# A change to a kernel

A Trainium2 kernel in raw Bass. Each change is traced through the code before it is run; then its result is given, and at the end why.

## The inputs

The reference program's inputs, by name, type and shape:

~~~text
x: float32 [4, 256, 256]
ctx_1024: float32 [4, 256, 128]
L0_xattn_in_proj_w: float32 [256, 128]
L0_xattn_conv_w: float32 [256, 4]
L0_xattn_conv_b: float32 [256]
L0_xattn_x_proj_w: float32 [40, 256]
L0_xattn_dt_proj_w: float32 [256, 8]
L0_xattn_dt_proj_b: float32 [256]
L0_xattn_A_log: float32 [256, 16]
L0_xattn_D: float32 [256]
L0_ffn_w_gate: float32 [1024, 256]
L0_ffn_w_up: float32 [1024, 256]
L0_ffn_w_down: float32 [256, 1024]
L1_xattn_in_proj_w: float32 [256, 128]
L1_xattn_conv_w: float32 [256, 1, 4]
L1_xattn_conv_b: float32 [256]
L1_xattn_x_proj_w: float32 [40, 256]
L1_xattn_dt_proj_w: float32 [256, 8]
L1_xattn_dt_proj_b: float32 [256]
L1_xattn_A_log: float32 [256, 16]
L1_xattn_D: float32 [256]
L1_ffn_gate_w: float32 [256, 8]
L1_ffn_w1: float32 [8, 256, 176]
L1_ffn_w3: float32 [8, 256, 176]
L1_ffn_w2: float32 [8, 176, 256]
~~~

## The kernel

This version passes the check below. Parts that the changes do not touch are left out, as marked.

~~~python
import numpy as np
import concourse.bass as bass
from concourse import mybir
from contextlib import ExitStack
P = 128
B, L, DX = 4, 256, 256
TOK = B * L
CH = 512
NB = CH // L
NCH = TOK // CH
TT = CH // P
DM, DI, DS, DR, DC = 128, 256, 16, 8, 4
HV = DI // P
EB = P // DS
# ... lines 15 to 20 left out
NE, EI = 8, 176
MOE = NE * EI
EPS = 1e-5
NPART = 3
PADW = DC - 1 + L
LEAD = 4
NDA, NHB = 5, 9
SUMLAG = 7
def tiles_of(p):
    return HID // P if p < NCH else MOE // P
def first_tile(p):
    return sum(tiles_of(i) for i in range(p))
def schedule():
    at = {}
    def put(slot, *step):
# ... lines 36 to 87 stand in the diff
def bank_uses():
    uses = []
# ... lines 90 to 107 stand in the diff
USE = bank_uses()
def build(nc, x, ctx_t, in_proj_t, channel, x_proj_t, dt_proj_t, a_log, w_gate_t, w_up_t, w_down_t,
          route_w, w1_t, w3_t, w2_t, sel_spread, sel_sum, perm, ident, sel_weight, small, out):
    f32, bf16, u32 = mybir.dt.float32, mybir.dt.bfloat16, mybir.dt.uint32
    ALU, ACT = mybir.AluOpType, mybir.ActivationFunctionType
    ctx = ExitStack()
    with ctx:
        def sb(name, shape, dt=f32):
            return ctx.enter_context(nc.sbuf_tensor(name, shape, dt))
        def sem(name):
            return ctx.enter_context(nc.semaphore(name))
        xs = sb("xs", [P, TOK // P, DX])
        ctxt = sb("ctxt", [P, TOK])
        inp = sb("inp", [P, 2, HV, P])
        chan = sb("chan", [P, 2, HV, 7])
        xpr = sb("xpr", [P, 2, HV, DR + 2 * DS])
# ... lines 124 to 129 left out
        hid = sb("hid", [P, MOE // P, CH])
# ... lines 131 to 135 left out
        sml = sb("sml", [P, NE + TT])
        sels = sb("sels", [NPART * 32, 4, P], bf16)
        selw = sb("selw", [NPART * NE, MOE], bf16)
        aneg = sb("aneg", [P, 2, BP])
        xbc = sb("xbc", [P, 2, HV, 2, EB, DS])
        dperm = sb("dperm", [P, 2, HV, P])
        xpad = sb("xpad", [P, HV, NB, PADW])
        conv = sb("conv", [P, HV, NB, L])
        u = sb("u", [P, 2, HV, CH])
        brep = sb("brep", [P, 2, CH])
# ... lines 146 to 155 stand in the diff
        hst = sb("hst", [P, NHB, CH])
        sz = sb("sz", [P, HV, CH])
        bns = [sb(f"bns{i}", [P, TT, 6]) for i in range(2)]
        mv = [sb(f"mv{i}", [P, TT, 2]) for i in range(2)]
        ve = [sb(f"ve{i}", [P, TT]) for i in range(2)]
        rstd = [sb(f"rstd{i}", [P, TT]) for i in range(2)]
        shift = sb("shift", [P, TT])
        xn = sb("xn", [P, TT, DX])
        xnt = sb("xnt", [P, KX, CH])
        th = sb("th", [P, 2, CH])
        lg = sb("lg", [P, TT, NE])
        top = sb("top", [P, TT, NE])
        tix = sb("tix", [P, TT, NE], u32)
# ... lines 169 to 177 left out
        whb = sb("whb", [P, TT, NPART, NE], bf16)
        wr = sb("wr", [P, TT, 2, NE])
        wprt = sb("wprt", [P, TT, NPART, NE])
        wts = sb("wts", [NPART * NE, CH], bf16)
        def bank(name):
            return ctx.enter_context(nc.psum_tensor(name, [P, CH], f32))
# ... lines 184 to 186 left out
        gen = [bank(f"gen{i}") for i in range(3)]
        in_ctx, in_sel, in_x, in_ffn, in_moe, in_w = (sem(n) for n in (
            "in_ctx", "in_sel", "in_x", "in_ffn", "in_moe", "in_w"))
        consts_made, a_exp, a_made = sem("consts_made"), sem("a_exp"), sem("a_made")
# ... lines 191 to 207 stand in the diff
        block = ctx.enter_context(nc.Block())
        NIN = {"ctx": 5, "sel": 4, "x": 1, "ffn": 3, "moe": 4}
        def full(eng, use):
            b, n = USE[use]
            eng.wait_ge(bank_full[b], n + 1)
            return gen[b]
        def free(ins, use):
            ins.then_inc(bank_read[USE[use][0]], 1)
        def wait_read(eng, use):
            b, n = USE[use]
            eng.wait_ge(bank_read[b], n + 1)
# ... lines 219 to 228 stand in the diff
            for k in range(NPART):
                for s in range(4):
                    sync.dma_start(stack[32 * k:32 * k + 32, h, :, s, :],
                                   parts[32 * s:32 * s + 32, k, :, h, :]).then_inc(stacked[h], 16)
        @block.sync
        def _(sync):
            sync.dma_start(ctxt[:], ctx_t).then_inc(in_ctx, 16)
            sync.dma_start(inp[:], in_proj_t).then_inc(in_ctx, 16)
            sync.dma_start(chan[:], channel).then_inc(in_ctx, 16)
            sync.dma_start(xpr[:], x_proj_t).then_inc(in_ctx, 16)
# ... lines 239 to 243 left out
            sync.dma_start(xs[:], x).then_inc(in_x, 16)
            sync.dma_start(idn[:], ident).then_inc(in_moe, 16)
            sync.dma_start(sml[:], small).then_inc(in_moe, 16)
            sync.dma_start(selw32, sel_weight).then_inc(in_moe, 16)
            sync.dma_start(rw[:], route_w).then_inc(in_moe, 16)
# ... lines 249 to 260 left out
            for c in range(NCH):
                for i in range(2):
                    p = NCH + c
                    wait_read(sync, ("down", p, i))
                    t = TT * c + 2 * i
                    sync.dma_start(out[:, t:t + 2, :], xs[:, t:t + 2, :]).then_inc(stored, 16)
            sync.wait_ge(stored, 16 * 2 * NCH)
        @block.tensor
        def _(pe):
            def claim(use):
                b, n = USE[use]
                if n >= 1:
                    pe.wait_ge(bank_read[b], n)
                return gen[b]
            def done(ins, use):
                ins.then_inc(bank_full[USE[use][0]], 1)
            def project(p):
                lay, c = divmod(p, NCH)
                if p == 0:
                    pe.wait_ge(in_ctx, 16 * NIN["ctx"])
                for h in range(HV):
# ... lines 282 to 300 stand in the diff
                for h in range(HV):
                    ps = claim(("project_dt", p, h))
                    done(nc.tensor.matmul(ps[:], dtp[:, lay, h, :], dtlo[:], start=True, stop=True),
                         ("project_dt", p, h))
            def spread(k, quantity, banks, ready):
# ... lines 306 to 308 left out
                if i == 0:
                    pe.wait_ge(stacked[h], 16 * 4 * NPART * (p + 1))
                nc.tensor.matmul(banks[k % 2][:], sels[:, j, :], stack[:, h, quantity, s, :],
                                 start=True, stop=True).then_inc(ready, 1)
# ... lines 313 to 320 left out
            def sum_batch(m):
# ... lines 322 to 324 left out
                if s == 0:
                    if half >= 1:
                        pe.wait_ge(y_gated, half)
                    if m == 0:
                        pe.wait_ge(consts_made, 2)
# ... lines 330 to 332 left out
                for j in range(4):
                    last = nc.tensor.matmul(yps[32 * j:32 * j + 32, :], sely[:, s, :], hst[:, (4 * m + j) % NHB, :],
                                            start=False, stop=(s == 3), skip_group_check=True)
                last.then_inc(y_summed, 1)
            def turn_y(p):
                if p == 0:
                    pe.wait_ge(in_moe, 16 * NIN["moe"])
                pe.wait_ge(y_gated, 2 * (p + 1))
                for i in range(2):
                    ps = claim(("turn_y", p, i))
                    for t in range(2):
                        for h in range(HV):
                            last = nc.tensor.transpose(ps[:, t * DX + h * P:t * DX + (h + 1) * P],
                                                       sz[:, h, (2 * i + t) * P:(2 * i + t + 1) * P], idn[:])
                    done(last, ("turn_y", p, i))
            def turn_x(p):
                pe.wait_ge(ffn_normed, p + 1)
                for k in range(KX):
                    ps = claim(("turn_x", p, k))
                    for t in range(TT):
                        last = nc.tensor.transpose(ps[:, t * P:(t + 1) * P], xn[:, t, k * P:(k + 1) * P], idn[:])
                    done(last, ("turn_x", p, k))
            def route(p):
                for k in range(KX):
                    wait_read(pe, ("turn_x", p, k))
                ps = claim(("route", p))
                for t in range(TT):
                    for k in range(KX):
                        last = nc.tensor.matmul(ps[:, t * NE:(t + 1) * NE], xnt[:, k, t * P:(t + 1) * P],
                                                rw[:, k, :], start=(k == 0), stop=(k == KX - 1))
                done(last, ("route", p))
            def turn_w(p):
                pe.wait_ge(weights_made, p - NCH + 1)
                ps = claim(("turn_w", p))
                for t in range(TT):
                    last = nc.tensor.transpose(ps[0:NPART * NE, t * P:(t + 1) * P],
                                               wprt[:, t].rearrange("p k e -> p (k e)"), idn[:])
                done(last, ("turn_w", p))
            def gate_or_up(p, t, which):
                if which == "gate" and t == 0:
                    for k in range(KX):
                        wait_read(pe, ("turn_x", p, k))
                    if p == 0:
                        pe.wait_ge(in_ffn, 16 * NIN["ffn"])
# ... lines 377 to 379 left out
                ps = claim((which, p, t))
                for k in range(KX):
                    last = nc.tensor.matmul(ps[:], w[:, k, t * P:(t + 1) * P], xnt[:, k, :],
                                            start=(k == 0), stop=(k == KX - 1))
                done(last, (which, p, t))
            def weight(p, t):
                if t == 0:
                    wait_read(pe, ("turn_w", p))
                ps = claim(("weight", p, t))
                done(nc.tensor.matmul(ps[:], selw[:, t * P:(t + 1) * P], wts[:], start=True, stop=True),
                     ("weight", p, t))
            def down(p, t):
                n = tiles_of(p)
                i, o = divmod(t, 2)
                if o == 0:
                    ps = claim(("down", p, i))
                    wait_hidden(pe, first_tile(p) + n - 1)
                else:
                    ps = gen[USE[("down", p, i)][0]]
                for k in range(n):
                    last = nc.tensor.matmul(ps[:, o * DX:(o + 1) * DX], hid[:, k, t * P:(t + 1) * P],
                                            wc[:, k, :], start=(k == 0), stop=(k == n - 1))
                if o == 1:
                    done(last, ("down", p, i))
            for slot in SLOTS:
# ... lines 405 to 408 left out
                m, r = divmod(slot - SUMLAG, 4)
                if r == 0 and 0 <= m < NBLK // 4:
                    sum_batch(m)
                for kind, p, *at in AT.get(slot, []):
# ... lines 413 to 419 stand in the diff
                        turn_y(p)
                    elif kind == "turn_x":
                        turn_x(p)
                    elif kind == "route":
                        route(p)
                    elif kind == "turn_w":
                        turn_w(p)
                    elif kind == "gate":
# ... lines 428 to 435 stand in the diff
        def _(act):
            steps = [0]
            def then(ins):
                steps[0] += 1
                ins.then_inc(act_step, 1)
                act.wait_ge(act_step, steps[0])
            def pad(p):
                if p == 0:
                    act.wait_ge(zeroed, 1)
# ... lines 445 to 451 stand in the diff
            def conv_silu(p):
                lay = p // NCH
# ... lines 454 to 495 stand in the diff
                    act.wait_ge(a_made, 1)
                    act.wait_ge(zeroed, 2)
                if k >= NDA:
                    act.wait_ge(scanned, k - NDA + 1)
                act.wait_ge(delta_spread, k + 1)
                nc.scalar.activation(da[:, k % NDA, :, 1:], dps[k % 2][:].rearrange("p (b l) -> p b l", b=NB)[:, :, 1:],
                                     ACT.Exp, scale=aneg[:, p // NCH, b:b + 1]).then_inc(decayed, 1)
            def gate_silu(p):
                act.wait_ge(gate_shift, p + 1)
                if p >= 1:
                    full(act, ("turn_y", p - 1, 1))
                for t in range(TT):
                    b, h = divmod(t, HV)
                    nc.scalar.activation(sz[:, h, b * L:(b + 1) * L], xs[:, TT * (p % NCH) + t, :], ACT.Silu,
                                         bias=shift[:, t:t + 1], scale=rstd[0][:, t:t + 1]).then_inc(gate_ready, 1)
            def keep_xt(p):
                for k in range(KX):
                    ps = full(act, ("turn_x", p, k))
                    ins = nc.scalar.activation(xnt[:, k, :], ps[:], ACT.Copy)
                    free(ins, ("turn_x", p, k))
            def tanh(p, t):
                n = first_tile(p) + t
                ps = full(act, ("gate", p, t))
                if n >= 2:
                    wait_hidden(act, n - 2)
                nc.scalar.activation(th[:, n % 2, :], ps[:], ACT.Tanh, scale=0.5).then_inc(tanh_ready, 1)
            act.wait_ge(in_sel, 16 * NIN["sel"])
            nc.scalar.activation(aneg[:], alog[:], ACT.Exp).then_inc(a_exp, 1)
            for slot in SLOTS:
                if 0 <= slot + LEAD < NBLK:
                    decay(slot + LEAD)
                for kind, p, *at in AT.get(slot, []):
                    if kind == "pad":
                        pad(p)
# ... lines 530 to 542 stand in the diff
                        keep_xt(p)
                    elif kind == "tanh":
                        tanh(p, at[0])
                    elif kind == "route_exp":
                        act.wait_ge(routed, p - NCH + 1)
                        nc.scalar.activation(e21[:], d21[:], ACT.Exp).then_inc(route_expd, 1)
                    elif kind == "keep_w":
                        ps = full(act, ("turn_w", p))
                        ins = nc.scalar.activation(wts[:], ps[0:NPART * NE, :], ACT.Copy)
                        free(ins, ("turn_w", p))
        @block.vector
        def _(dve):
            steps = [0]
            def then(ins):
# ... lines 557 to 596 stand in the diff
                if k % BP == 0:
                    wait_read(dve, ("project_bc", p, 0))
                nc.vector.tensor_tensor(ups[k % 2][:], ups[k % 2][:], brep[:, p % 2, :], ALU.mult)\
                    .then_inc(weighted, 1)
            def scan(k):
# ... lines 602 to 605 left out
                nc.vector.tensor_tensor_scan(hst[:, k % NHB, :], da[:, k % NDA].rearrange("p b l -> p (b l)"),
                                             ups[k % 2][:], 0.0, ALU.mult, ALU.add).then_inc(scanned, 1)
            def gate_y(half):
                p, h = divmod(half, HV)
# ... lines 610 to 629 stand in the diff
                                               op0=ALU.mult, op1=ALU.mult).then_inc(gate_shift, 1)
            def add_y(p):
                c = p % NCH
                for i in range(2):
                    ps = full(dve, ("turn_y", p, i))
                    t = TT * c + 2 * i
                    rows = xs[:, t:t + 2, :].rearrange("p a b -> p (a b)")
# ... lines 637 to 648 stand in the diff
                ins.then_inc(ffn_normed, 1)
            def hidden(p, t):
                n = first_tile(p) + t
                dve.wait_ge(tanh_ready, n + 1)
                ps = full(dve, ("gate", p, t))
                ins = nc.vector.scalar_tensor_tensor(out=th[:, n % 2, :], in0=th[:, n % 2, :], scalar=1.0, in1=ps[:],
                                                     op0=ALU.add, op1=ALU.mult)
# ... lines 656 to 670 stand in the diff
                rows = xs[:, t:t + 2, :].rearrange("p a b -> p (a b)")
                ins = nc.vector.tensor_tensor(rows, ps[:], rows, ALU.add)
                free(ins, ("down", p, i))
            def top2(p):
                ps = full(dve, ("route", p))
                ins = nc.vector.tensor_copy(lg[:].rearrange("p t e -> p (t e)"), ps[:, 0:TT * NE])
# ... lines 677 to 684 stand in the diff
                dve.wait_ge(route_expd, p - NCH + 1)
                then(nc.vector.tensor_scalar(s21[:], e21[:], 1.0, None, ALU.add))
                then(nc.vector.reciprocal(p1[:], s21[:]))
                then(nc.vector.tensor_tensor(p2[:], e21[:], p1[:], ALU.mult))
                for t in range(TT):
                    nc.vector.tensor_scalar(m1[:, t, :], sml[:, 0:NE], tif[:, t, 0:1], p1[:, t:t + 1],
                                            ALU.is_equal, ALU.mult)
                    ins = nc.vector.tensor_scalar(m2[:, t, :], sml[:, 0:NE], tif[:, t, 1:2], p2[:, t:t + 1],
                                                  ALU.is_equal, ALU.mult)
                then(ins)
                then(nc.vector.tensor_tensor(wtok[:], m1[:], m2[:], ALU.add))
                left = wtok[:]
                for k in range(NPART):
# ... lines 698 to 702 left out
            nc.vector.memset(xpad[:, :, :, 0:DC - 1], 0.0).then_inc(zeroed, 1)
# ... lines 704 to 711 left out
            ins.then_inc(consts_made, 1)
            dve.wait_ge(in_sel, 16 * NIN["sel"])
            nc.vector.tensor_copy(sels[:], sels32)
            for lay in range(2):
                for h in range(HV):
                    ins = nc.vector.tensor_scalar(dperm[:, lay, h, :], prm[:], chan[:, lay, h, 6:7], None, ALU.mult)
            ins.then_inc(consts_made, 1)
            dve.wait_ge(a_exp, 1)
            nc.vector.tensor_scalar(aneg[:], aneg[:], -1.0, None, ALU.mult).then_inc(a_made, 1)
            for slot in SLOTS:
# ... lines 722 to 726 left out
                if r == 0 and 0 <= half < NBLK // BH:
                    gate_y(half)
                if slot == 0:
# ... lines 730 to 745 stand in the diff
                        add_y(p)
                    elif kind == "ffn_norm":
                        ffn_norm(p)
                    elif kind == "top2":
                        top2(p)
                    elif kind == "route_w":
# ... lines 752 to 757 stand in the diff
        def _(pool):
            def times_c(k):
                p = k // BP
                pool.wait_ge(scanned, k + 1)
                if k % BP == 0:
# ... lines 763 to 781 stand in the diff
    a = {k: np.ascontiguousarray(v) for k, v in inputs.items()}
    f = np.float32
    q = np.arange(P)
    chan_of_q = 32 * (q // 8 % 4) + 8 * (q // 32) + q % 8
    order = np.concatenate([h * P + chan_of_q for h in range(HV)])
    layers = ("L0_xattn_", "L1_xattn_")
    def stacked(name, lay_out):
        return np.stack([lay_out(a[n + name]) for n in layers])
    def rows(w):
        return w[order].reshape(HV, P, -1).transpose(1, 0, 2)
# ... lines 792 to 808 left out
        "route_w": k_tiles(a["L1_ffn_gate_w"]),
# ... lines 810 to 827 left out
~~~

## The check

Each version is built for the chip and then run in the instruction-level simulator with its race detector on. The run must end, and the outputs must be finite and agree with the reference within bounds. A version can fail by a data race, a semaphore race, a deadlock, NaN or inf, wrong values, a read of memory that it has not written, or a refusal by the build. The simulator fills memory that was never written with NaN and refuses most reads of bytes that still belong to an earlier tile. The race detector takes semaphore waits and drains, with what follows from them, as order. Queue order serves between TensorE's matmuls and transposes, except in the row-tile case below; on another engine it does not order a compute instruction's write after an earlier compute instruction's read, whatever the distance. It also counts as data races, when nothing orders them, two engines on one PSUM bank and 32-partition quadrant, reads included; two matmuls from different row tiles of one tiling mode into one bank and quadrant; and two Pool instructions in which different Q7 cores both read or both write the same 16 partitions, the cores being counted from each operand's start partition. A wait on an engine's compute instruction covers its earlier compute instructions. Most reads of SBUF or PSUM bytes last written under another tensor's name are refused, padding included.

## Change 1, to the kernel above

~~~diff
--- before.py
+++ after.py
@@ -36,52 +36,68 @@
         at.setdefault(slot, []).append(step)
     for p in range(NPASS):
         s = BP * (p - 1)
-        put(s + 0, "project", p)
-        put(s + 1, "pad", p)
-        put(s + 2, "conv", p, 0)
-        put(s + 3, "conv", p, 1)
-        put(s + 5, "conv_silu", p)
-        put(s + 6, "project_bc", p)
-        put(s + 7, "keep_bc", p)
-        put(s + 8, "project_dt", p)
-        put(s + 9, "dt_exp", p)
-        put(s + 10, "delta", p)
-        for q in range(2):
-            put(s + 11 + q, "hi", p, q)
-            put(s + 12 + q, "rest", p, q)
-            put(s + 13 + q, "mid", p, q)
-            put(s + 14 + q, "lo", p, q)
+        put(s - 12, "project", p)
+        put(s - 10, "pad", p)
+        for k in range(DC):
+            put(s - 8 + k, "tap", p, k)
+        put(s - 3, "conv_silu", p)
+        for i in range(3):
+            put(s - 1 + i, "project_bc", p, i)
+            put(s + 1 + i, "keep_bc", p, i)
+        put(s + 4, "project_dt", p)
+        put(s + 6, "dt_bias", p)
+        put(s + 7, "dt_abs", p)
+        put(s + 8, "dt_exp", p)
+        put(s + 9, "dt_ln", p)
+        put(s + 11, "round_up", p)
+        for h, k in ((0, s + 12), (1, s + 14)):
+            put(k, "lost", p, h)
+            put(k + 1 + h, "log_sum", p, h)
+            put(k + 2 + 2 * h, "delta", p, h)
+            put(k + 4 + 2 * h, "delta_u", p, h)
+        for (q, h), k in zip(((0, 0), (1, 0), (0, 1), (1, 1)), (s + 15, s + 17, s + 19, s + 21)):
+            put(k, "hi", p, q, h)
+            put(k + 2, "rest", p, q, h)
+            put(k + 3, "mid", p, q, h)
+            put(k + 5, "lo", p, q, h)
         s = BP * p
-        put(s + 3, "gate_stats", p)
-        put(s + 4, "gate_rstd", p)
-        put(s + 5, "gate_shift", p)
-        put(s + 6, "gate_silu", p)
+        put(s + 10, "gate_stats", p)
+        put(s + 11, "gate_aggr", p)
+        put(s + 12, "gate_rstd", p)
+        put(s + 14, "gate_shift", p)
+        put(s + 15, "gate_silu", p)
         s = BP * (p + 1)
-        put(s + 4, "turn_y", p)
-        put(s + 5, "add_y", p)
-        put(s + 6, "ffn_rstd", p)
-        put(s + 7, "ffn_norm", p)
-        put(s + 9, "turn_x", p)
-        put(s + 10, "keep_xt", p)
         moe = p >= NCH
-        if moe:
-            put(s + 11, "route", p)
-            put(s + 12, "top2", p)
-            put(s + 13, "route_exp", p)
-            put(s + 14, "route_w", p)
-            put(s + 15, "turn_w", p)
-            put(s + 16, "keep_w", p)
+        put(s + 7, "turn_y", p)
+        put(s + 8, "add_y", p)
+        put(s + 9, "ffn_stats", p)
+        put(s + 10, "ffn_aggr", p)
+        put(s + 11, "ffn_rstd", p)
+        put(s + 13, "ffn_norm", p)
+        put(s + 14, "turn_x", p)
+        put(s + 15, "keep_xt", p)
         n = tiles_of(p)
         for i in range(2 * n):
-            k = s + (16 + (i * 3) // 4 if moe else 11 + i)
+            k = s + 17 + i
             put(k, "gate" if i % 2 == 0 else "up", p, i // 2)
             put(k + 1, "tanh" if i % 2 == 0 else "hidden", p, i // 2)
-        k = s + (32 if moe else 28)
+        k = s + 17 + 2 * n + 1
+        if moe:
+            put(s + 17, "route", p)
+            put(s + 18, "top2", p)
+            put(s + 20, "route_exp", p)
+            put(s + 22, "route_w", p)
+            put(s + 24, "turn_w", p)
+            put(s + 25, "keep_w", p)
+            for t in range(n):
+                j = s + max(27 + t, 20 + 2 * t)
+                put(j, "weight", p, t)
+                put(j + 1, "weigh", p, t)
+            k = s + 20 + 2 * n
         for t in range(TT):
-            put(k + t, "down", p, t)
-        put(k + TT // 2, "add_down", p, 0)
-        put(k + TT, "add_down", p, 1)
-        put(k + TT, "store", p)
+            put(k + t + t // 2, "down", p, t)
+        put(k + 2, "add_down", p, 0)
+        put(k + 5, "add_down", p, 1)
     return at
 AT = schedule()
 SLOTS = range(min(AT), max(AT) + 1)
@@ -90,18 +106,10 @@
     for slot in SLOTS:
         for step in AT.get(slot, []):
             kind, p = step[0], step[1]
-            if kind in ("project", "project_dt"):
-                uses += [(kind, p, h) for h in range(HV)]
-            elif kind == "project_bc":
-                uses += [(kind, p, i) for i in range(3)]
-            elif kind in ("turn_y", "turn_x"):
-                uses += [(kind, p, h) for h in range(2)]
-            elif kind in ("route", "turn_w", "gate"):
+            if kind in ("project", "project_dt", "turn_y", "turn_x"):
+                uses += [(kind, p, i) for i in range(2)]
+            elif kind in ("project_bc", "route", "turn_w", "gate", "up", "weight"):
                 uses.append(step)
-            elif kind == "up":
-                uses.append(step)
-                if p >= NCH:
-                    uses.append(("weight",) + step[1:])
             elif kind == "down" and step[2] % 2 == 0:
                 uses.append(("down", p, step[2] // 2))
     return {u: (n % 3, n // 3) for n, u in enumerate(uses)}
@@ -146,10 +154,10 @@
         crep = sb("crep", [P, 2, CH])
         dtlo = sb("dtlo", [DR, CH])
         dtv = conv[:].rearrange("p h b l -> p (h b l)")
-        dta = sb("dta", [P, HV * CH])
         dtt = sb("dtt", [P, HV * CH])
         dtl = sb("dtl", [P, HV * CH])
-        val = sb("val", [P, 2, HV * CH])
+        dta = sb("dta", [P, HV * CH])
+        val = sb("val", [P, 2, HV, CH])
         parts = sb("parts", [P, NPART, 2, HV, CH], bf16)
         stack = sb("stack", [NPART * 32, HV, 2, 4, CH], bf16)
         da = sb("da", [P, NDA, NB, L])
@@ -191,17 +199,20 @@
         zeroed = sem("zeroed")
         bank_full = [sem(f"bank_full{i}") for i in range(3)]
         bank_read = [sem(f"bank_read{i}") for i in range(3)]
-        convolved, u_ready = sem("convolved"), sem("u_ready")
-        dt_ready, val_ready = sem("dt_ready"), sem("val_ready")
+        tapped, u_ready = sem("tapped"), sem("u_ready")
+        abs_ready, exp_ready, ln_ready, rounded, lost_ready, log_summed = (sem(n) for n in (
+            "abs_ready", "exp_ready", "ln_ready", "rounded", "lost_ready", "log_summed"))
+        delta_ready, delta_u_ready = sem("delta_ready"), sem("delta_u_ready")
         hi_ready, rest_ready, mid_ready, lo_ready = (sem(n) for n in (
             "hi_ready", "rest_ready", "mid_ready", "lo_ready"))
         stacked = [sem(f"stacked{h}") for h in range(HV)]
         delta_spread, decayed, u_spread, weighted, scanned, c_weighted, y_summed, y_gated = (sem(n) for n in (
             "delta_spread", "decayed", "u_spread", "weighted", "scanned", "c_weighted", "y_summed", "y_gated"))
-        gate_var, gate_rstd, gate_shift, gate_ready = (sem(n) for n in (
-            "gate_var", "gate_rstd", "gate_shift", "gate_ready"))
-        ffn_var, ffn_rstd, ffn_normed, tanh_ready = (sem(n) for n in (
-            "ffn_var", "ffn_rstd", "ffn_normed", "tanh_ready"))
+        stats_made, aggregated, var_ready, rstd_ready = (
+            [sem(f"{n}_{norm}") for norm in ("gate", "ffn")]
+            for n in ("stats_made", "aggregated", "var_ready", "rstd_ready"))
+        gate_shift, gate_ready, ffn_normed, tanh_ready = (sem(n) for n in (
+            "gate_shift", "gate_ready", "ffn_normed", "tanh_ready"))
         routed, route_expd, weights_made = (sem(n) for n in ("routed", "route_expd", "weights_made"))
         stored = sem("stored")
         act_step, dve_step, pool_step = sem("act_step"), sem("dve_step"), sem("pool_step")
@@ -219,10 +230,12 @@
         def wait_hidden(eng, n):
             p = max(i for i in range(NPASS) if first_tile(i) <= n)
             wait_read(eng, ("up" if p < NCH else "weight", p, n - first_tile(p)))
+        def order(p, q, h):
+            return 4 * p + 2 * h + q + 1
         def stack_parts(sync, p, h):
-            sync.wait_ge(hi_ready, 2 * (p + 1))
-            sync.wait_ge(mid_ready, 2 * (p + 1))
-            sync.wait_ge(lo_ready, 2 * (p + 1))
+            sync.wait_ge(hi_ready, order(p, 1, h))
+            sync.wait_ge(mid_ready, order(p, 1, h))
+            sync.wait_ge(lo_ready, order(p, 1, h))
             if p >= 1:
                 sync.wait_ge(delta_spread, BP * (p - 1) + BH * (h + 1))
                 sync.wait_ge(u_spread, BP * (p - 1) + BH * (h + 1))
@@ -282,19 +295,18 @@
                     ps = claim(("project", p, h))
                     done(nc.tensor.matmul(ps[:], inp[:, lay, h, :], ctxt[:, c * CH:(c + 1) * CH],
                                           start=True, stop=True), ("project", p, h))
-            def project_bc(p):
+            def project_bc(p, i):
                 lay = p // NCH
-                pe.wait_ge(u_ready, 2 * (p + 1))
-                if p == 0:
-                    pe.wait_ge(consts_made, 1)
-                for i in range(3):
-                    ps = claim(("project_bc", p, i))
-                    for h in range(HV):
-                        lhs = (xbc[:, lay, h, i].rearrange("p c n -> p (c n)") if i < 2
-                               else xpr[:, lay, h, 0:DR])
-                        o = ps[:] if i < 2 else ps[0:DR, :]
-                        last = nc.tensor.matmul(o, lhs, u[:, p % 2, h, :], start=(h == 0), stop=(h == HV - 1))
-                    done(last, ("project_bc", p, i))
+                if i == 0:
+                    pe.wait_ge(u_ready, 2 * (p + 1))
+                    if p == 0:
+                        pe.wait_ge(consts_made, 1)
+                ps = claim(("project_bc", p, i))
+                for h in range(HV):
+                    lhs = xbc[:, lay, h, i].rearrange("p c n -> p (c n)") if i < 2 else xpr[:, lay, h, 0:DR]
+                    o = ps[:] if i < 2 else ps[0:DR, :]
+                    last = nc.tensor.matmul(o, lhs, u[:, p % 2, h, :], start=(h == 0), stop=(h == HV - 1))
+                done(last, ("project_bc", p, i))
             def project_dt(p):
                 lay = p // NCH
                 wait_read(pe, ("project_bc", p, 2))
@@ -413,7 +425,7 @@
                     if kind == "project":
                         project(p)
                     elif kind == "project_bc":
-                        project_bc(p)
+                        project_bc(p, at[0])
                     elif kind == "project_dt":
                         project_dt(p)
                     elif kind == "turn_y":
@@ -428,8 +440,8 @@
                         gate_or_up(p, at[0], "gate")
                     elif kind == "up":
                         gate_or_up(p, at[0], "up")
-                        if p >= NCH:
-                            weight(p, at[0])
+                    elif kind == "weight":
+                        weight(p, at[0])
                     elif kind == "down":
                         down(p, at[0])
         @block.scalar
@@ -445,7 +457,7 @@
                 for h in range(HV):
                     ps = full(act, ("project", p, h))
                     if p >= 1:
-                        act.wait_ge(convolved, 2 * (p - 1) + h + 1)
+                        act.wait_ge(tapped, DC * HV * p)
                     ins = nc.scalar.activation(xpad[:, h, :, DC - 1:], ps[:].rearrange("p (b l) -> p b l", b=NB),
                                                ACT.Copy)
                     free(ins, ("project", p, h))
@@ -454,42 +466,49 @@
                 if p >= 2:
                     act.wait_ge(y_summed, 8 * (p - 2) + 5)
                 for h in range(HV):
-                    act.wait_ge(convolved, 2 * p + h + 1)
+                    act.wait_ge(tapped, DC * HV * p + HV * (DC - 1) + h + 1)
                     nc.scalar.activation(u[:, p % 2, h, :], conv[:, h].rearrange("p b l -> p (b l)"), ACT.Silu,
                                          bias=chan[:, lay, h, 4:5]).then_inc(u_ready, 1)
-            def keep_bc(p):
-                if p >= 2:
+            def keep_bc(p, i):
+                if p >= 2 and i == 0:
                     act.wait_ge(weighted, BP * (p - 1))
+                if p >= 2 and i == 1:
                     act.wait_ge(c_weighted, BP * (p - 1))
-                for i, dst in enumerate((brep[:, p % 2, :], crep[:, p % 2, :], dtlo[:])):
-                    ps = full(act, ("project_bc", p, i))
-                    ins = nc.scalar.activation(dst, ps[:] if i < 2 else ps[0:DR, :], ACT.Copy)
-                    free(ins, ("project_bc", p, i))
+                ps = full(act, ("project_bc", p, i))
+                dst = (brep[:, p % 2, :], crep[:, p % 2, :], dtlo[:])[i]
+                free(nc.scalar.activation(dst, ps[:] if i < 2 else ps[0:DR, :], ACT.Copy), ("project_bc", p, i))
+            def dt_bias(p):
+                if p >= 1:
+                    act.wait_ge(delta_ready, 2 * p)
+                for h in range(HV):
+                    ps = full(act, ("project_dt", p, h))
+                    free(nc.scalar.activation(dtv[:, h * CH:(h + 1) * CH], ps[:], ACT.Identity,
+                                              bias=chan[:, p // NCH, h, 5:6]), ("project_dt", p, h))
+            def dt_abs(p):
+                for h in range(HV):
+                    wait_read(act, ("project_dt", p, h))
+                if p >= 1:
+                    act.wait_ge(lost_ready, 2 * p)
+                nc.scalar.activation(dtt[:], dtv, ACT.Abs).then_inc(abs_ready, 1)
             def dt_exp(p):
-                lay = p // NCH
+                act.wait_ge(abs_ready, p + 1)
+                nc.scalar.activation(dtt[:], dtt[:], ACT.Exp, scale=-1.0).then_inc(exp_ready, 1)
+            def dt_ln(p):
+                act.wait_ge(exp_ready, p + 1)
                 if p >= 1:
-                    act.wait_ge(val_ready, 2 * p)
-                for h in range(HV):
-                    ps = full(act, ("project_dt", p, h))
-                    ins = nc.scalar.activation(dtv[:, h * CH:(h + 1) * CH], ps[:], ACT.Identity,
-                                               bias=chan[:, lay, h, 5:6])
-                    free(ins, ("project_dt", p, h))
-                for h in range(HV):
-                    wait_read(act, ("project_dt", p, h))
-                then(nc.scalar.activation(dta[:], dtv, ACT.Abs))
-                then(nc.scalar.activation(dtt[:], dta[:], ACT.Exp, scale=-1.0))
-                nc.scalar.activation(dtl[:], dtt[:], ACT.Ln, bias=1.0).then_inc(dt_ready, 1)
-            def hi(p, q):
-                act.wait_ge(val_ready, 2 * p + q + 1)
+                    act.wait_ge(log_summed, 2 * p)
+                nc.scalar.activation(dtl[:], dtt[:], ACT.Ln, bias=1.0).then_inc(ln_ready, 1)
+            def hi(p, q, h):
+                if q == 0:
+                    act.wait_ge(delta_ready, 2 * p + h + 1)
+                else:
+                    act.wait_ge(delta_u_ready, 2 * p + h + 1)
                 if p >= 1:
-                    for h in range(HV):
-                        act.wait_ge(stacked[h], 16 * 4 * NPART * p)
-                nc.scalar.activation(parts[:, 0, q].rearrange("p h t -> p (h t)"), val[:, q, :], ACT.Copy)\
-                    .then_inc(hi_ready, 1)
-            def mid(p, q):
-                act.wait_ge(rest_ready, 2 * p + q + 1)
-                nc.scalar.activation(parts[:, 1, q].rearrange("p h t -> p (h t)"), val[:, q, :], ACT.Copy)\
-                    .then_inc(mid_ready, 1)
+                    act.wait_ge(stacked[h], 16 * 4 * NPART * p)
+                nc.scalar.activation(parts[:, 0, q, h, :], val[:, q, h, :], ACT.Copy).then_inc(hi_ready, 1)
+            def mid(p, q, h):
+                act.wait_ge(rest_ready, order(p, q, h))
+                nc.scalar.activation(parts[:, 1, q, h, :], val[:, q, h, :], ACT.Copy).then_inc(mid_ready, 1)
             def decay(k):
                 p, b = divmod(k, BP)
                 if k == 0:
@@ -530,13 +549,19 @@
                     elif kind == "conv_silu":
                         conv_silu(p)
                     elif kind == "keep_bc":
-                        keep_bc(p)
+                        keep_bc(p, at[0])
+                    elif kind == "dt_bias":
+                        dt_bias(p)
+                    elif kind == "dt_abs":
+                        dt_abs(p)
                     elif kind == "dt_exp":
                         dt_exp(p)
+                    elif kind == "dt_ln":
+                        dt_ln(p)
                     elif kind == "hi":
-                        hi(p, at[0])
+                        hi(p, *at)
                     elif kind == "mid":
-                        mid(p, at[0])
+                        mid(p, *at)
                     elif kind == "gate_silu":
                         gate_silu(p)
                     elif kind == "keep_xt":
@@ -557,40 +582,31 @@
                 steps[0] += 1
                 ins.then_inc(dve_step, 1)
                 dve.wait_ge(dve_step, steps[0])
-            def taps(p, h):
-                lay = p // NCH
-                wait_read(dve, ("project", p, h))
+            def tap(p, k):
+                for h in range(HV):
+                    w = chan[:, p // NCH, h, k:k + 1]
+                    if k == 0:
+                        wait_read(dve, ("project", p, h))
+                        if p >= 1:
+                            dve.wait_ge(delta_ready, 2 * (p - 1) + h + 1)
+                        ins = nc.vector.tensor_scalar(conv[:, h], xpad[:, h, :, 0:L], w, None, ALU.mult)
+                    else:
+                        dve.wait_ge(tapped, DC * HV * p + HV * (k - 1) + h + 1)
+                        ins = nc.vector.scalar_tensor_tensor(out=conv[:, h], in0=xpad[:, h, :, k:k + L], scalar=w,
+                                                             in1=conv[:, h], op0=ALU.mult, op1=ALU.add)
+                    ins.then_inc(tapped, 1)
+            def round_up(p):
+                dve.wait_ge(exp_ready, p + 1)
                 if p >= 1:
-                    dve.wait_ge(u_ready, 2 * (p - 1) + h + 1)
-                then(nc.vector.tensor_scalar(conv[:, h], xpad[:, h, :, 0:L], chan[:, lay, h, 0:1], None, ALU.mult))
-                for k in range(1, DC):
-                    ins = nc.vector.scalar_tensor_tensor(out=conv[:, h], in0=xpad[:, h, :, k:k + L],
-                                                         scalar=chan[:, lay, h, k:k + 1], in1=conv[:, h],
-                                                         op0=ALU.mult, op1=ALU.add)
-                    if k < DC - 1:
-                        then(ins)
-                    else:
-                        ins.then_inc(convolved, 1)
-            def delta(p):
-                dve.wait_ge(dt_ready, p + 1)
+                    dve.wait_ge(delta_ready, 2 * p)
+                nc.vector.tensor_scalar(dta[:], dtt[:], 1.0, -1.0, ALU.add, ALU.add).then_inc(rounded, 1)
+            def delta(p, h):
+                dve.wait_ge(log_summed, 2 * p + h + 1)
                 if p >= 1:
-                    dve.wait_ge(mid_ready, 2 * p)
-                then(nc.vector.tensor_scalar(dta[:], dtt[:], 1.0, -1.0, ALU.add, ALU.add))
-                then(nc.vector.tensor_tensor(dta[:], dtt[:], dta[:], ALU.subtract))
-                then(nc.vector.tensor_tensor(dta[:], dta[:], dtl[:], ALU.add))
-                then(nc.vector.scalar_tensor_tensor(out=val[:, 0, :], in0=dtv, scalar=0.0, in1=dta[:],
-                                                    op0=ALU.max, op1=ALU.add))
-                nc.vector.tensor_tensor(val[:, 1, :], val[:, 0, :], u[:, p % 2].rearrange("p h t -> p (h t)"),
-                                        ALU.mult).then_inc(val_ready, 2)
-            def rest_of(p, q):
-                dve.wait_ge(hi_ready, 2 * p + q + 1)
-                nc.vector.tensor_tensor(val[:, q, :], val[:, q, :], parts[:, 0, q].rearrange("p h t -> p (h t)"),
-                                        ALU.subtract).then_inc(rest_ready, 1)
-            def lo(p, q):
-                dve.wait_ge(mid_ready, 2 * p + q + 1)
-                nc.vector.tensor_tensor(parts[:, 2, q].rearrange("p h t -> p (h t)"), val[:, q, :],
-                                        parts[:, 1, q].rearrange("p h t -> p (h t)"),
-                                        ALU.subtract).then_inc(lo_ready, 1)
+                    dve.wait_ge(lo_ready, order(p - 1, 0, h))
+                nc.vector.scalar_tensor_tensor(out=val[:, 0, h, :], in0=dtv[:, h * CH:(h + 1) * CH], scalar=0.0,
+                                               in1=dta[:, h * CH:(h + 1) * CH], op0=ALU.max, op1=ALU.add)\
+                    .then_inc(delta_ready, 1)
             def times_b(k):
                 p = k // BP
                 dve.wait_ge(u_spread, k + 1)
@@ -610,20 +626,25 @@
                 dve.wait_ge(y_summed, 4 * half + 4)
                 dve.wait_ge(gate_ready, TT * (p + 1))
                 nc.vector.tensor_tensor(sz[:, h, :], yps[:], sz[:, h, :], ALU.mult).then_inc(y_gated, 1)
-            def stats(which, tiles):
-                for i, t in enumerate(tiles):
-                    then(nc.vector.bn_stats(bns[which][:, i, :], xs[:, t, :]))
-                    then(nc.vector.bn_aggr(mv[which][:, i, :], bns[which][:, i, :]))
-                return nc.vector.tensor_scalar(ve[which][:], mv[which][:, :, 1], EPS, None, ALU.add)
+            def stats(which, c):
+                for i in range(TT):
+                    nc.vector.bn_stats(bns[which][:, i, :], xs[:, TT * c + i, :]).then_inc(stats_made[which], 1)
+            def aggregate(which, n):
+                for i in range(TT):
+                    dve.wait_ge(stats_made[which], TT * n + i + 1)
+                    nc.vector.bn_aggr(mv[which][:, i, :], bns[which][:, i, :]).then_inc(aggregated[which], 1)
+                dve.wait_ge(aggregated[which], TT * (n + 1))
+                nc.vector.tensor_scalar(ve[which][:], mv[which][:, :, 1], EPS, None, ALU.add)\
+                    .then_inc(var_ready[which], 1)
             def gate_stats(p):
                 if p == 0:
                     dve.wait_ge(in_x, 16 * NIN["x"])
                 if p >= NCH:
                     for i in range(2):
                         wait_read(dve, ("down", p - NCH, i))
-                stats(0, range(TT * (p % NCH), TT * (p % NCH + 1))).then_inc(gate_var, 1)
+                stats(0, p % NCH)
             def gate_shift_of(p):
-                dve.wait_ge(gate_rstd, p + 1)
+                dve.wait_ge(rstd_ready[0], p + 1)
                 if p >= 1:
                     dve.wait_ge(gate_ready, TT * p)
                 nc.vector.scalar_tensor_tensor(out=shift[:], in0=mv[0][:, :, 0], scalar=-1.0, in1=rstd[0][:],
@@ -637,12 +658,13 @@
                     dve.wait_ge(gate_ready, TT * (p + 1))
                     ins = nc.vector.tensor_tensor(rows, ps[:], rows, ALU.add)
                     free(ins, ("turn_y", p, i))
+            def ffn_stats(p):
                 for i in range(2):
                     wait_read(dve, ("turn_y", p, i))
-                stats(1, range(TT * c, TT * (c + 1))).then_inc(ffn_var, 1)
+                stats(1, p % NCH)
             def ffn_norm(p):
                 c = p % NCH
-                dve.wait_ge(ffn_rstd, p + 1)
+                dve.wait_ge(rstd_ready[1], p + 1)
                 for t in range(TT):
                     ins = nc.vector.tensor_scalar(xn[:, t, :], xs[:, TT * c + t, :], mv[1][:, t, 0:1],
                                                   rstd[1][:, t:t + 1], ALU.subtract, ALU.mult)
@@ -656,15 +678,13 @@
                 free(ins, ("gate", p, t))
                 wait_read(dve, ("gate", p, t))
                 ps = full(dve, ("up", p, t))
-                dst = th[:, n % 2, :] if p >= NCH else hid[:, t, :]
-                ins = nc.vector.scalar_tensor_tensor(out=dst, in0=th[:, n % 2, :], scalar=0.5, in1=ps[:],
+                ins = nc.vector.scalar_tensor_tensor(out=hid[:, t, :], in0=th[:, n % 2, :], scalar=0.5, in1=ps[:],
                                                      op0=ALU.mult, op1=ALU.mult)
                 free(ins, ("up", p, t))
-                if p >= NCH:
-                    wait_read(dve, ("up", p, t))
-                    ps = full(dve, ("weight", p, t))
-                    ins = nc.vector.tensor_tensor(hid[:, t, :], ps[:], th[:, n % 2, :], ALU.mult)
-                    free(ins, ("weight", p, t))
+            def weigh(p, t):
+                wait_read(dve, ("up", p, t))
+                ps = full(dve, ("weight", p, t))
+                free(nc.vector.tensor_tensor(hid[:, t, :], ps[:], hid[:, t, :], ALU.mult), ("weight", p, t))
             def add_down(p, i):
                 ps = full(dve, ("down", p, i))
                 t = TT * (p % NCH) + 2 * i
@@ -677,8 +697,11 @@
                 free(ins, ("route", p))
                 wait_read(dve, ("route", p))
                 for t in range(TT):
-                    then(nc.vector.max(top[:, t, :], lg[:, t, :]))
-                    then(nc.vector.max_index(tix[:, t, :], top[:, t, :], lg[:, t, :]))
+                    ins = nc.vector.max(top[:, t, :], lg[:, t, :])
+                then(ins)
+                for t in range(TT):
+                    ins = nc.vector.max_index(tix[:, t, :], top[:, t, :], lg[:, t, :])
+                then(ins)
                 then(nc.vector.tensor_copy(tif[:], tix[:, :, 0:2]))
                 nc.vector.tensor_tensor(d21[:], top[:, :, 1], top[:, :, 0], ALU.subtract).then_inc(routed, 1)
             def route_weights(p):
@@ -730,16 +753,20 @@
                     dve.wait_ge(in_moe, 16 * NIN["moe"])
                     nc.vector.tensor_copy(selw[:], selw32).then_inc(consts_made, 1)
                 for kind, p, *at in AT.get(slot, []):
-                    if kind == "conv":
-                        taps(p, at[0])
+                    if kind == "tap":
+                        tap(p, at[0])
+                    elif kind == "round_up":
+                        round_up(p)
                     elif kind == "delta":
-                        delta(p)
-                    elif kind == "rest":
-                        rest_of(p, at[0])
-                    elif kind == "lo":
-                        lo(p, at[0])
+                        delta(p, at[0])
                     elif kind == "gate_stats":
                         gate_stats(p)
+                    elif kind == "gate_aggr":
+                        aggregate(0, p)
+                    elif kind == "ffn_stats":
+                        ffn_stats(p)
+                    elif kind == "ffn_aggr":
+                        aggregate(1, p)
                     elif kind == "gate_shift":
                         gate_shift_of(p)
                     elif kind == "add_y":
@@ -752,6 +779,8 @@
                         route_weights(p)
                     elif kind == "hidden":
                         hidden(p, at[0])
+                    elif kind == "weigh":
+                        weigh(p, at[0])
                     elif kind == "add_down":
                         add_down(p, at[0])
         @block.gpsimd
@@ -763,19 +792,56 @@
                     wait_read(pool, ("project_bc", p, 1))
                 nc.gpsimd.tensor_tensor(hst[:, k % NHB, :], hst[:, k % NHB, :], crep[:, p % 2, :], ALU.mult)\
                     .then_inc(c_weighted, 1)
-            def power(which, var, ready, n):
-                pool.wait_ge(var, n + 1)
+            def power(which, n):
+                pool.wait_ge(var_ready[which], n + 1)
                 if n == 0 and which == 0:
                     pool.wait_ge(in_moe, 16 * NIN["moe"])
-                nc.gpsimd.tensor_tensor(rstd[which][:], ve[which][:], sml[:, NE:NE + TT], ALU.pow).then_inc(ready, 1)
+                nc.gpsimd.tensor_tensor(rstd[which][:], ve[which][:], sml[:, NE:NE + TT], ALU.pow)\
+                    .then_inc(rstd_ready[which], 1)
+            def lost(p, h):
+                pool.wait_ge(rounded, p + 1)
+                part = slice(h * CH, (h + 1) * CH)
+                nc.gpsimd.tensor_tensor(dta[:, part], dtt[:, part], dta[:, part], ALU.subtract).then_inc(lost_ready, 1)
+            def log_sum(p, h):
+                pool.wait_ge(ln_ready, p + 1)
+                pool.wait_ge(lost_ready, 2 * p + h + 1)
+                part = slice(h * CH, (h + 1) * CH)
+                nc.gpsimd.tensor_tensor(dta[:, part], dta[:, part], dtl[:, part], ALU.add).then_inc(log_summed, 1)
+            def delta_u(p, h):
+                pool.wait_ge(delta_ready, 2 * p + h + 1)
+                pool.wait_ge(u_ready, 2 * p + h + 1)
+                if p >= 1:
+                    pool.wait_ge(lo_ready, order(p - 1, 1, h))
+                nc.gpsimd.tensor_tensor(val[:, 1, h, :], val[:, 0, h, :], u[:, p % 2, h, :], ALU.mult)\
+                    .then_inc(delta_u_ready, 1)
+            def rest(p, q, h):
+                pool.wait_ge(hi_ready, order(p, q, h))
+                if q == 0:
+                    pool.wait_ge(delta_u_ready, 2 * p + h + 1)
+                nc.gpsimd.tensor_tensor(val[:, q, h, :], val[:, q, h, :], parts[:, 0, q, h, :], ALU.subtract)\
+                    .then_inc(rest_ready, 1)
+            def lo(p, q, h):
+                pool.wait_ge(mid_ready, order(p, q, h))
+                nc.gpsimd.tensor_tensor(parts[:, 2, q, h, :], val[:, q, h, :], parts[:, 1, q, h, :], ALU.subtract)\
+                    .then_inc(lo_ready, 1)
             for slot in SLOTS:
                 if 0 <= slot < NBLK:
                     times_c(slot)
                 for kind, p, *at in AT.get(slot, []):
                     if kind == "gate_rstd":
-                        power(0, gate_var, gate_rstd, p)
+                        power(0, p)
                     elif kind == "ffn_rstd":
-                        power(1, ffn_var, ffn_rstd, p)
+                        power(1, p)
+                    elif kind == "lost":
+                        lost(p, at[0])
+                    elif kind == "log_sum":
+                        log_sum(p, at[0])
+                    elif kind == "delta_u":
+                        delta_u(p, at[0])
+                    elif kind == "rest":
+                        rest(p, *at)
+                    elif kind == "lo":
+                        lo(p, *at)
 def kernel(**inputs):
     import concourse.bacc as bacc
     from concourse.bass_utils import run_bass_kernel_spmd
~~~

### Trace

**Step 1. The diff, hunk by hunk.**
- `schedule()`: nearly every step moves. `conv` becomes `tap`; the softplus is cut into `dt_bias` to `delta_u`; `hi`/`rest`/`mid`/`lo` gain `h`; `weight` and `weigh` become steps of their own; `store` goes.
- `bank_uses()`: `project_bc` is one use per step, and `weight` is its own use. Banks gen0..2.
- Buffers: `dta` moves, `val` becomes `[P, 2, HV, CH]`, same size.
- Semaphores: `tapped`, `abs_ready`, `exp_ready`, `ln_ready`, `rounded`, `lost_ready`, `log_summed`, `delta_ready`, `delta_u_ready`, and lists per norm.
- Sync: `order(p, q, h)` in `stack_parts`. `wait_hidden` stands there as context, unchanged.
- PE: `project_bc(p, i)`; `weight` is called from its own step.
- ACT: `pad`, `conv_silu`, `keep_bc`, `dt_*`, `hi`, `mid`.
- DVE: `tap`, `round_up`, `delta`, split stats, `hidden` without the weight multiply, new `weigh`, batched `top2`.
- Pool: `lost`, `log_sum`, `delta_u`, `rest`, `lo`.

**Step 2. Is conv, shared with `dtv`, safe?** `tap(p,0)` waits `delta_ready` for 2(p-1)+h+1. For p=1, h=0 that is 1, for p=3, h=1 it is 6. Delta waits `log_summed`, which follows `ln_ready`, `exp_ready` and `abs_ready`, so the Abs read of `dtv` is over too. `conv_silu` waits 8p+6+h+1: 7 and 8 for p=0, 31 and 32 for p=3, the increments of tap k=3. `dt_bias` overwriting what `conv_silu` read is ordered by the PE: `project_bc` waits `u_ready` 2(p+1) before any `project_dt` can be full. `pad` waits 8p taps. Closed.

**Step 3. The softplus chain: does each in-place write have its wait?** `dt_exp` waits `abs_ready`, `dt_ln` waits `exp_ready`. `round_up` writes `dta` after `exp_ready` and after `delta_ready` 2p. `lost` waits `rounded`; `log_sum` waits both `ln_ready` and `lost_ready` 2p+h+1. May `dt_abs(p+1)` overwrite `dtt` while `dt_ln(p)` reads it? `dt_bias(p+1)`, earlier on ACT, waits for both deltas of pass p, which came after `ln_ready`. Ordered.

**Step 4. Does `order` match issue order?** The schedule gives (q,h) = (0,0),(1,0),(0,1),(1,1) at s+15, 17, 19, 21. `4 * p + 2 * h + q + 1` gives 1,2,3,4 for p=0 and 13..16 for p=3, the same sequence. Deltas are at s+14 and s+18, `delta_u` at s+16 and s+20, all ahead of their `hi`. `rest` for q=0 also waits `delta_u_ready`, so `val[:, 0]` is not changed under its Pool reader. `delta` and `delta_u` wait for the previous pass's `lo`. The operands on Pool are all SBUF, as the Trainium skill's PSUM page demands of GpSimd. Nothing found.

**Step 5. Stats.** `bn_aggr` waits `stats_made` TT*n+i+1, the `ve` write waits `aggregated` TT*(n+1). Overwriting `mv[1]` after `ffn_norm(n-1)` is ordered by `hidden`, whose gate bank is full only after `turn_x` waited `ffn_normed`. `mv[0]` is ordered by `gate_ready`, waited in `gate_y`. Sound.

**Step 6. Who now reads the weight bank, and who waits on that read?** Before, `hidden` performed the weight multiply itself, directly after the up multiply. Now `free(nc.vector.tensor_tensor(hid[:, t, :], ps[:], hid[:, t, :], ALU.mult), ("weight", p, t))` stands in `weigh`, at j+1 with j = s + max(27+t, 20+2t). `tanh` contains `if n >= 2: wait_hidden(act, n - 2)`, and `wait_hidden` still says `("up" if p < NCH else "weight", p, n - first_tile(p))`. Thus a MoE tanh waits for `weigh` of two tiles back, not for the up read.

**Step 7. Slots of pass 2.** The printed constants give MOE = 8*176 = 1408, 11 tiles. Relative to s = BP*(p+1):
- tanh t is at s+18+2t: t=0 at 18, t=1 at 20, t=2 at 22, t=10 at 38.
- `route_exp` at 20, `route_w` at 22, `turn_w` at 24, `keep_w` at 25.
- weight 0 on the PE at 27, `weigh` 0 on DVE at 28.

Tanh 0 and 1 of pass 2 wait for the last two tiles of pass 1, p < NCH, hence "up" reads. Those come from `hidden` before the downs of pass 1 and are met. Tanh 2 has n = first_tile(2)+2, so n-2 is tile 0 of pass 2: it waits for the read of ("weight", 2, 0).

**Step 8. Can that read happen while ACT stands at s+22?** Following the producers:
- DVE `weigh(2,0)` does `ps = full(dve, ("weight", p, t))`, which needs the PE's weight matmul.
- PE `weight(2,0)` has `if t == 0: wait_read(pe, ("turn_w", p))`.
- That read is freed only by ACT in `keep_w`: `ins = nc.scalar.activation(wts[:], ...)`, then `free(ins, ("turn_w", p))`, at s+25.
- ACT issues its block in program order; `keep_w` at s+25 stands behind tanh 2 at s+22.

So ACT waits on DVE, DVE on PE, PE on a later ACT instruction. The cycle is closed.

**Step 9. Could a different increment meet the wait?** `wait_read` asks `bank_read[b] >= n + 1`. The PE claims use n of a bank only after `bank_read` reached n, so a count of n+1 requires the read of exactly this weight use. A later use of the bank cannot be claimed first. No timing avoids it. The hidden PE lines 377-379 lie in `gate_or_up`, and no line there could move an ACT instruction forward. The value of HID does not matter either, since the tiles concerned are those of pass 2.

**Step 10. Is the queue itself stopped sooner by another bank wait?** Some PE claims look one slot ahead: `project(3)` shares slot s+20 of pass 0 with up 1, and its second half claims the bank of gate 1, read by `hidden` at s+21. Whether DVE's head work at s+21 needs a later PE spread lies in omitted lines 405-408 and 722-726, so this stays undecided; if it did, it would be a deadlock as well.

**Step 11. Remaining places.** `down` waits through `wait_hidden` for the last tile's weight read, at s+41 before s+42. `hid` is written by `hidden`, whose up read `weigh` waits for. In `top2`, `then(ins)` on the last max covers the earlier ones. `keep_bc` i=2 overwrites `dtlo` only after a PE use issued behind `project_dt(p-1)`. No race or unwritten read shows.

**Step 12. Weighing.** The certain fault is the stale "weight" in `wait_hidden`: ACT at tanh tile 2 of pass 2, DVE at `weigh` 0, PE at `weight` 0, with `keep_w` behind the blocked tanh. The possible one-slot-ahead wait is of the same kind. The forecast is a deadlock in the first MoE pass, at the latest.

Verdict before the run: it deadlocks (chance of passing: 3 in 100).

### Result

The version deadlocked.

~~~text
DeadlockException: Deadlock detected!
simulate(): machine quiescent with 25 timeline(s) still parked — deadlock:
  core 0 I-1236: parked on SemWait { wait: SyncWait { sync_type: semaphore, id: 136, ant_name: Some("scanned"), wait_mode: sem_ge_imm, wait_value: Some(121), wait_reg: None }, receive_overhead_ns: 29 }
  core 0 I-208: parked on SemWait { wait: SyncWait { sync_type: semaphore, id: 115, ant_name: Some("bank_read2"), wait_mode: sem_ge_imm, wait_value: Some(38), wait_reg: None }, receive_overhead_ns: 0 }
  core 0 I-2227: parked on SemWait { wait: SyncWait { sync_type: semaphore, id: 115, ant_name: Some("bank_read2"), wait_mode: sem_ge_imm, wait_value: Some(30), wait_reg: None }, receive_overhead_ns: 8 }
  core 0 I-3489: parked on SemWait { wait: SyncWait { sync_type: semaphore, id: 151, ant_name: Some("tanh_ready"), wait_mode: sem_ge_imm, wait_value: Some(19), wait_reg: None }, receive_overhead_ns: 11 }
  core 0 I-4207: parked on SemWait { wait: SyncWait { sync_type: semaphore, id: 136, ant_name: Some("scanned"), wait_mode: sem_ge_imm, wait_value: Some(121), wait_reg: None }, receive_overhead_ns: 35 }
[cut]
~~~

## Trying a fix

Steps 6 to 8 found it: `bank_read2` at least 30 is exactly the read of ("weight", 2, 0), use 89 of the bank list, asked for by tanh tile 2; DVE's `tanh_ready` 19 is `hidden` for that tile. The 38 is sync waiting for ("down", 2, 0), use 113.

~~~diff
--- before.py
+++ after.py
@@ -537,5 +537,6 @@
                 ps = full(act, ("gate", p, t))
                 if n >= 2:
-                    wait_hidden(act, n - 2)
+                    q = p if t >= 2 else p - 1
+                    wait_read(act, ("up", q, n - 2 - first_tile(q)))
                 nc.scalar.activation(th[:, n % 2, :], ps[:], ACT.Tanh, scale=0.5).then_inc(tanh_ready, 1)
             act.wait_ge(in_sel, 16 * NIN["sel"])
~~~

The last reader of `th` is now the up multiply in `hidden`, so tanh needs only that read, made three slots earlier; `down` still waits for `weigh` through `wait_hidden`. Recounting the bank list from use 84 on, each claim needs a read at most one slot ahead, as `project(3)` already did in slot 52. The remaining risk is a fault in the MoE passes that the deadlock hid, in left-out lines or the split `weigh`. Chance of passing: 85 in 100.

The patched version passed the check.

The run confirms that the ACT wait was the fault and that no second fault stood behind it in this check; the patched version was not run on a chip. The patch cures the fault, drops only order that `th` does not need and keeps the split of `weigh`. The uses 89 and 113 and slot 52 rest on left-out constants, 8 tiles in a dense pass, `NPASS` = 4 and `BP` = 32, which the try did not say.

## Why change 1 failed

A wait before a buffer is overwritten has to follow that buffer's last reader, and an in-order engine must not wait for work that needs its own later instruction. Both follow from the code's waits; the Trainium skill's PSUM page calls the ScalarE and VectorE queues strict FIFO.

The old kernel was protected because `hidden` itself made the weight read, with `keep_w` scheduled before tile 2's tanh. A chip would hang too (not run).

The trace in hindsight. The forecast was right; steps 6 to 8 decided it by finding the stale "weight" wait. Step 12 is false in "DVE at `weigh` 0, PE at `weight` 0": `weigh(2, 0)` is at s+28, but DVE stops at `hidden(2, 2)`, s+23, as `tanh_ready` 19 shows. With PE's weight 0 at s+27 and DVE stopped, PE likely stands earlier, on a `scanned` wait from omitted lines. Step 8's longer chain through `keep_w` is a real dependence, but the shorter ACT and DVE cycle closes first.

Step 10 rested on left-out lines; the patched version passed with those slots unchanged, so its doubt did not deadlock.

To carry over. When a bank read moves out of one step into a later one, check every helper that waits on that read by name, and compare the waiter's slot with the new reader's slot and with what stands before that reader on its in-order engine.
